# A change to a kernel

A Trainium2 kernel in raw Bass. Each change is traced through the code before it is run; then its result is given, and at the end why.

## The inputs

From the reference program:

~~~python
kernel_name = 'mk_flamingo_gated_d1_seqx_r4_b375f2'
~~~

The reference program's inputs, by name, type and shape:

~~~text
x: float32 [4, 512, 512]
ctx_1024: float32 [4, 512, 256]
g_xattn: float32 [1]
g_ffn: float32 [1]
L0_xattn_in_proj_w: float32 [512, 256]
L0_xattn_conv_w: float32 [512, 4]
L0_xattn_conv_b: float32 [512]
L0_xattn_x_proj_w: float32 [48, 512]
L0_xattn_dt_proj_w: float32 [512, 16]
L0_xattn_dt_proj_b: float32 [512]
L0_xattn_A_log: float32 [512, 16]
L0_xattn_D: float32 [512]
L0_ffn_W1: float32 [7, 512, 512]
L0_ffn_Wg: float32 [7, 512, 512]
L0_ffn_W2: float32 [7, 512, 512]
L0_ffn_Ws1: float32 [512, 512]
L0_ffn_Wsg: float32 [512, 512]
L0_ffn_Ws2: float32 [512, 512]
L0_ffn_gate_w: float32 [512, 7]
L0_ffn_gate_b: float32 [7]
L0_ffn_biases: float32 [7]
~~~

## The kernel

This version passes the check below. Parts that the changes do not touch are left out, as marked.

~~~python
from contextlib import ExitStack
import concourse.bass as bass
from concourse import mybir
F32 = mybir.dt.float32
F32R = mybir.dt.float32r
ALU = mybir.AluOpType
ACT = mybir.ActivationFunctionType
AX_X = mybir.AxisListType.X
P = 128
NAMES = ["x", "ctxT", "g_xattn", "g_ffn", "in_wT", "conv_w", "conv_b", "xproj_wT", "dt_wT", "dt_b", "A_log", "D",
         "W1", "Wg", "W2", "Ws1", "Wsg", "Ws2", "gate_w", "gate_b", "biases", "ident", "earlier"]
def gated_block(nc, t, out):
    NB, L, DI = t["x"].shape
    DM = t["ctxT"].shape[1]
    NE = t["W1"].shape[0]
    DS = t["A_log"].shape[1]
    DC = t["conv_w"].shape[1]
    DR = t["dt_wT"].shape[0]
    XP = DR + 2 * DS
    TOP_K = 3
    EPS = 1e-5
    T = DI // P
    KM = DM // P
    STEPS = NE + 1
    assert L == DI and t["W1"].shape[1:] == (DI, DI)
    assert DS == 16 and NE == 7 and NB >= 3
    xd_dram = nc.dram_tensor("xd_scratch", (NB, 2 * DS, L), F32, kind="Internal").ap()
    xin_dram = nc.dram_tensor("xin_scratch", (NB, P, T, L), F32, kind="Internal").ap()
    split_dram = nc.dram_tensor("split_scratch", (STEPS, 3, P, T, 2 * DI), F32, kind="Internal").ap()
    with ExitStack() as ctx:
        def sb(name, shape, dt=F32):
            return ctx.enter_context(nc.sbuf_tensor(name, shape, dt))
        def sem(name):
            return ctx.enter_context(nc.semaphore(name))
# ... lines 35 to 45 left out
        half_tgx = sb("half_tgx", [P, 1])
        diag_D = sb("diag_D", [P, T, P])
# ... lines 48 to 54 left out
        ident = sb("ident", [P, P])
        earlier = sb("earlier", [P, NE, NE])
# ... lines 57 to 59 left out
        y_rows = sb("y_rows", [P, T, DI])
        z2 = sb("z2", [P, T, L])
# ... lines 62 to 66 left out
        c_cols = sb("c_cols", [P, T, DS])
# ... lines 68 to 91 left out
        ps_h1 = [ctx.enter_context(nc.psum_tensor(f"ps_h1{i}", [P, L], F32)) for i in range(2)]
        ps_hg = ctx.enter_context(nc.psum_tensor("ps_hg", [P, L], F32))
        ps_y = [ctx.enter_context(nc.psum_tensor(f"ps_y{i}", [P, L], F32)) for i in range(3)]
        ps_mid = [ctx.enter_context(nc.psum_tensor(f"ps_mid{i}", [P, L], F32)) for i in range(2)]
        conv_ps = [ps_h1[0], ps_h1[1], ps_hg, ps_y[0]]
        staged = [acc[:, KM + i, :] for i in range(2)]
        const_ld = sem("const_ld")
        setup_v = sem("setup_v")
        setup_a = sem("setup_a")
# ... lines 101 to 107 left out
        warm = sem("warm")
        in_staged = sem("in_staged")
# ... lines 110 to 139 left out
        y_ready = sem("y_ready")
# ... lines 141 to 165 left out
        raw_ld = [raw_ld0, raw_ld1, raw_ld2]
        bc_ld = [bc_ld0, bc_ld1]
        RING = len(bc_ld)
        mid_done = [sem(f"mid_done{i}") for i in range(2)]
        mid_read = [sem(f"mid_read{i}") for i in range(2)]
        split_st = [[sem(f"split{n}_st{j}") for j in range(T)] for n in "1g2"]
        split_ld = [[sem(f"split{n}_ld{j}") for j in range(T)] for n in "1g2"]
        WARM_START, WARM_CONV, WARM_NORM = 9, 17, 29
        NCONST = 14
        def some(count):
            return not (isinstance(count, int) and count <= 0)
        def half(w, j, low):
            part = w_split[w][:, j, low * DI:(low + 1) * DI]
            return part.rearrange("p (k c) -> p k c", k=T) if w < 2 else part
        block = ctx.enter_context(nc.Block())
        def conv_in(m, et):
            return st[1][:, et, :] if some(m) else conv_ps[et][:]
        def bcast(a, n):
            return a.rearrange("(a n) -> a n", a=1).broadcast_to([P, n])
        FRONT = ["xproj", "init0", "dt0", "init1", "dt1", "ccols", "dt2", "init2", "dt3", "init3", "z0", "z1", "z2", "z3"]
        SUMS = len(FRONT)
        COLUMNS = SUMS + T * DS
        MID_FIRST = COLUMNS + T
        MID_TURN = MID_FIRST + 2
        assert MID_FIRST % 2 == 0 and MID_TURN % 2 == 0
        def mid(m, place):
            o = place + (2 if some(m) else 0)
            before = o // 2 + (MID_FIRST // 2 + MID_TURN // 2 * (m - 1) if some(m) else 0)
            return o % 2, before
        def taken(m, place):
            bank, before = mid(m, place)
            return mid_read[bank], before + 1
        def mid_router(b, place):
            return place, MID_FIRST // 2 + MID_TURN // 2 * b
        def front_place(name):
            return FRONT.index(name)
        def sum_place(n, i):
            return SUMS + T * n + i
        def column_place(i):
            return COLUMNS + i
        @block.sync
        def _(sp):
            small = [
# ... lines 209 to 221 left out
            def load_xin(m):
                sp.wait_ge(y_ready, T * m)
                sp.dma_start(st[1][:], xin_dram[bass.ds(m, 1)].rearrange("a p t l -> p (a t) l")).then_inc(xin_ld, 16)
            def load_x(m):
                if some(m):
                    sp.wait_ge(scan_done, 2 * DS * m)
                sp.dma_start(dA[1][:], t["x"][bass.ds(m, 1)].rearrange("a (i p) d -> p (a i) d", p=P)).then_inc(xz_ld, 16)
            def load_x_rows(m):
                sp.wait_ge(da_ready, T * DS * (m + 1))
                sp.dma_start(x_rows[:], t["x"][bass.ds(m, 1)].rearrange("a (i p) d -> p (a i) d", p=P)).then_inc(xres_ld, 16)
            def store_xd(m):
                sp.wait_ge(*taken(m, front_place("xproj")))
                sp.dma_start(xd_dram[bass.ds(m, 1)].rearrange("a r l -> (a r) l"), xdbl[DR:XP, :]).then_inc(xd_st, 16)
            def load_b(m, n):
                if n < RING:
                    sp.wait_ge(xd_st, 16 * (m + 1))
                else:
                    sp.wait_ge(bmul_done, 2 * (DS * m + n - RING + 1))
                src = xd_dram[bass.ds(m, 1)][:, bass.ds(n, 1), :].rearrange("a r l -> (a r) l").broadcast_to([P, L])
                sp.dma_start(b_all[n % RING][:], src).then_inc(bc_ld[n % RING], 16)
# ... lines 242 to 247 left out
            def load_up(step, e):
                load_matrix(0, "Ws1" if e is None else "W1", w1h, w1l, step, e)
                load_matrix(1, "Wsg" if e is None else "Wg", wgh, wgl, step, e)
            def load_down(step, e):
                load_matrix(2, "Ws2" if e is None else "W2", w2h, w2l, step, e)
# ... lines 253 to 258 left out
            def store_up(step, tiles=range(T)):
                for j in tiles:
                    store_part(0, step, j)
                    store_part(1, step, j)
            def store_down(step):
                for j in range(T):
                    store_part(2, step, j)
# ... lines 266 to 276 left out
            def fetch_up(b, e, tiles=range(T)):
                for j in tiles:
                    fetch_part(0, b, e, j)
                    fetch_part(1, b, e, j)
            def fetch_down(b, e):
                for j in range(T):
                    fetch_part(2, b, e, j)
# ... lines 284 to 368 left out
        def _(pe):
            def three_passes(out_, lhs, rhs, sides, first, last):
                for q, (a, c) in enumerate(sides):
                    mm = pe.matmul(out_, lhs[a], rhs[c], start=first and q == 0, stop=last and q == len(sides) - 1)
                return mm
            def keep_warm(count, bank):
                for _ in range(count):
                    pe.matmul(bank[:], gw_hi[:, 0, :], gw_hi[:].rearrange("p k e -> p (k e)"),
                              start=True, stop=True).then_inc(warm, 1)
            def in_proj(m, et):
                context = next_ctxT if m % 2 else ctxT
                if m == 0:
                    bank = conv_ps[et]
                else:
                    bank = ps_y[1 + et % 2]
                    if T * (m - 1) + et >= 2:
                        pe.wait_ge(in_staged, T * (m - 1) + et - 1)
                    if et == 0:
                        if m % 2:
                            pe.wait_ge(next_ctx_ld, 16 * ((m + 1) // 2))
                        else:
                            pe.wait_ge(ctx_ld, 16 * (m // 2 + 1))
                for k in range(KM):
                    mm = pe.matmul(bank[:], in_w[:, k, et * P:(et + 1) * P], context[:, k, :],
                                   start=k == 0, stop=k == KM - 1)
                mm.then_inc(inproj_done, 1)
            def mid_free(bank, before):
                if some(before):
                    pe.wait_ge(mid_read[bank], before)
            def front(m, *names):
                for name in names:
                    bank, before = mid(m, front_place(name))
                    ps, kind, i = ps_mid[bank], name.rstrip("0123"), int(name[-1]) if name[-1] in "0123" else 0
                    mid_free(bank, before)
                    if kind == "xproj":
                        for et in range(T):
                            pe.wait_ge(u_ready, T * m + et + 1)
                            mm = pe.matmul(ps[0:XP, :], xproj_w[:, et, :], u[:, et, :], start=et == 0, stop=et == T - 1)
                    elif kind == "init":
                        for et in range(T):
                            mm = pe.matmul(ps[:, et * P:(et + 1) * P], u[:, et, i * P:(i + 1) * P], diag_D[:, et, :],
                                           start=True, stop=True)
                    elif kind == "dt":
                        pe.wait_ge(*taken(m, front_place("xproj")))
                        mm = pe.matmul(ps[:], dt_w[:, i * P:(i + 1) * P], xdbl[0:DR, :], start=True, stop=True)
                    elif kind == "ccols":
                        pe.wait_ge(*taken(m, front_place("xproj")))
                        for i in range(T):
                            mm = pe.matmul(ps[:, i * DS:(i + 1) * DS], xdbl[0:XP, i * P:(i + 1) * P],
                                           ident[0:XP, XP - DS:XP], start=True, stop=True)
                    else:
                        pe.wait_ge(zn_ready, T * (m + 1))
                        for et in range(T):
                            mm = pe.transpose(ps[:, et * P:(et + 1) * P], dA[1][:, et, i * P:(i + 1) * P], ident[:])
                    mm.then_inc(mid_done[bank], 1)
            def state_to_rows(m, n, i):
                bank, before = mid(m, sum_place(n, i))
                pe.wait_ge(scan_done, 2 * (DS * m + n + 1))
                mid_free(bank, before)
                for et in range(T):
                    mm = pe.transpose(ps_mid[bank][:, et * P:(et + 1) * P], st[n % 2][:, et, i * P:(i + 1) * P], ident[:])
                mm.then_inc(mid_done[bank], 1)
            def x2_to_columns(m):
                for i in range(T):
                    bank, before = mid(m, column_place(i))
                    pe.wait_ge(x2_ready, T * m + i + 1)
                    mid_free(bank, before)
                    for k in range(T):
                        mm = pe.transpose(ps_mid[bank][:, k * P:(k + 1) * P], st[0][:, i, k * P:(k + 1) * P], ident[:])
                    mm.then_inc(mid_done[bank], 1)
            def router_columns(b):
                bank, before = mid_router(b, 0)
                mid_free(bank, before)
                for k in range(T):
                    mm = three_passes(ps_mid[bank][:], [gw_hi[:, k, :], gw_lo[:, k, :]], [x_hi[:, k, :], x_lo[:, k, :]],
                                      ((0, 0), (0, 1), (1, 0)), k == 0, k == T - 1)
                mm.then_inc(mid_done[bank], 1)
            def router_rows(b):
                bank, before = mid_router(b, 1)
                pe.wait_ge(mid_read[0], mid_router(b, 0)[1] + 1)
                mid_free(bank, before)
                for i in range(T):
# ... lines 451 to 489 left out
            def step_(step, between=lambda g: None, before_down=None):
                for j in range(T):
                    up(step, j)
                    between(2 * j)
                    gate(step, j)
                    between(2 * j + 1)
                if some(step):
                    pe.wait_ge(acc_done, T * step)
                down_high(step, (0, 1))
                between(2 * T)
                down_low(step, (0, 1))
                between(2 * T + 1)
                down_high(step, (2,))
                down_low(step, (2,))
                between(2 * T + 2)
                pe.wait_ge(acc_done, T * step + 1)
                down_high(step, (3,))
                down_low(step, (3,))
                between(2 * T + 3)
            def shared_step(b, m=None):
                def between(g):
                    if g == 1:
                        router_columns(b)
                    if g == 3:
                        router_rows(b)
                    if m is not None:
                        front(m, *{5: ("xproj", "init0"), 6: ("dt0", "init1"), 7: ("dt1", "ccols"), 8: ("dt2", "init2"),
                                   9: ("dt3", "init3"), 10: ("z0", "z1")}.get(g, ()))
                pe.wait_ge(*taken(b, column_place(T - 1)))
                step_(STEPS * b, between)
            def state_sums(m, first):
                def between(g):
                    n = first + g // T
                    if 0 <= n < DS:
                        state_to_rows(m, n, g % T)
                return between
            def batch(b, m):
                shared_step(b, m)
                step_(STEPS * b + 1, lambda g: front(m, *{4: ("z2",), 5: ("z3",)}.get(g, ())))
                for e in range(2, NE):
                    step_(STEPS * b + e, state_sums(m, 3 * (e - 2)))
                step_(STEPS * b + NE, state_sums(m, DS - 1))
                x2_to_columns(m)
# ... lines 533 to 541 left out
            pe.wait_ge(setup_v, 8)
            pe.wait_ge(setup_a, 2 + T)
            keep_warm(WARM_CONV, ps_mid[0])
            front(0, *FRONT)
            for n in range(DS):
                for i in range(T):
                    state_to_rows(0, n, i)
                if n < 2 * T:
                    in_proj(2 + n // T, n % T)
            keep_warm(WARM_NORM, ps_h1[0])
            x2_to_columns(0)
            batch(0, 1)
            with pe.Fori(1, NB - 1) as b:
# ... lines 555 to 559 left out
        def _(act):
# ... lines 561 to 569 left out
            def front_conv(m):
# ... lines 571 to 574 left out
                for et in range(T):
                    if not some(m):
                        act.wait_ge(inproj_done, et + 1)
                    act.activation(u[:, et, :], conv_in(m, et), ACT.Identity, bias=conv_b[:, et:et + 1],
                                   scale=conv_w[:, et, DC - 1:DC]).then_inc(tap0_done, 1)
            def front_tanh(m):
                if some(m):
                    act.wait_ge(scan_done, 2 * DS * m)
                for et in range(T):
                    act.wait_ge(conv_done, T * (DC - 1) * m + T * (DC - 2) + et + 1)
                    act.activation(dA[0][:, et, :], u[:, et, :], ACT.Tanh, scale=0.5).then_inc(ut_done, 1)
            def front_z(m, tiles):
                if some(m):
                    act.wait_ge(acc_done, T * (STEPS * (m - 1) + 1))
                for i in tiles:
                    bank, before = mid(m, front_place(f"z{i}"))
                    act.wait_ge(mid_done[bank], before + 1)
                    act.activation(z2[:, i, :], ps_mid[bank][:], ACT.Tanh, scale=0.5).then_inc(zt_ready, 1)
            def front_init(m, i):
                if i == 0 and some(m):
                    act.wait_ge(x1_ready, T * m)
                bank, before = mid(m, front_place(f"init{i}"))
                act.wait_ge(mid_done[bank], before + 1)
                act.activation(y_rows[:, i, :], ps_mid[bank][:], ACT.Copy).then_inc(mid_read[bank], 1)
            def front_xd(m):
                bank, before = mid(m, front_place("xproj"))
                act.wait_ge(mid_done[bank], before + 1)
                if some(m):
                    act.wait_ge(xd_st, 16 * m)
                act.activation(xdbl[:], ps_mid[bank][0:XP, :], ACT.Copy).then_inc(mid_read[bank], 1)
            def front_ccols(m):
                bank, before = mid(m, front_place("ccols"))
                act.wait_ge(mid_done[bank], before + 1)
                ps = ps_mid[bank][:, 0:T * DS].rearrange("p (t n) -> p t n", t=T)
                act.activation(c_cols[:], ps, ACT.Copy).then_inc(mid_read[bank], 1)
            def front_dt(m, et):
                if et == 0:
                    act.wait_ge(u_ready, T * (m + 1))
                bank, before = mid(m, front_place(f"dt{et}"))
                act.wait_ge(mid_done[bank], before + 1)
                act.activation(dA[0][:, et, :], ps_mid[bank][:], ACT.Abs, bias=dt_b[:, et:et + 1]).then_inc(dt_read, 1)
                act.activation(delta[:, et, :], ps_mid[bank][:], ACT.Relu, bias=dt_b[:, et:et + 1]).then_inc(mid_read[bank], 1)
                act.wait_ge(dt_read, T * m + et + 1)
                act.activation(dA[0][:, et, :], dA[0][:, et, :], ACT.Exp, scale=-1.0).then_inc(e_ready, 1)
            def front_ln(m, tiles):
                if 0 in tiles:
                    if some(m):
                        act.wait_ge(xh_ready, T * m)
                for et in tiles:
                    act.wait_ge(e_ready, T * m + et + 1)
                    act.activation(st[0][:, et, :], dA[0][:, et, :], ACT.Ln, bias=ones[:, 0:1]).then_inc(ln_ready, 1)
            def decay(m, n, et):
                odd = n % 2
                if et == 0:
                    act.wait_ge(zero_done, 2 * m + 1 + odd)
                if et % 2 == 0 and some(DS * m + n - 1):
                    act.wait_ge(scan_done, 2 * (DS * m + n - 2) + et // 2 + 1)
                act.activation(dA[odd][:, et, 1:L], delta[:, et, 1:L], ACT.Exp,
                               scale=neg_A[:, et, n:n + 1]).then_inc(da_ready, 1)
            def decays(m, first, last):
                for q in range(first, last):
                    if q < T * DS:
                        decay(m, q // T, q % T)
            def stage(m, et):
                bank, q = ps_y[1 + et % 2], T * (m - 1) + et
                if q >= 2:
                    act.wait_ge(xin_st[et % 2], 16 * (q // 2))
                act.wait_ge(inproj_done, T * m + et + 1)
                act.activation(staged[et % 2], bank[:], ACT.Copy).then_inc(in_staged, 1)
                act.wait_ge(in_staged, q + 1)
                act.dma_start(xin_dram[m][:, et, :], staged[et % 2]).then_inc(xin_st[et % 2], 16)
            def x_high(m):
                for i in range(T):
                    bank, before = mid(m, column_place(i))
                    act.wait_ge(mid_done[bank], before + 1)
                    ps = ps_mid[bank][:].rearrange("p (k l) -> p k l", k=T)
                    act.activation(x_hi[:, :, i * P:(i + 1) * P], ps, ACT.Copy).then_inc(xh_ready, 1)
            def router_exp(b):
                act.wait_ge(r_sub, b + 1)
                act.activation(probs[:], logits[:], ACT.Exp).then_inc(r_exp, 1)
            def router_columns(b):
                bank, before = mid_router(b, 0)
                act.wait_ge(mid_done[bank], before + 1)
                act.wait_ge(xd_st, 16 * (b + 1))
                act.activation(logits_T[:], ps_mid[bank][0:NE, :], ACT.Copy).then_inc(mid_read[bank], 1)
            def router_rows(b):
                bank, before = mid_router(b, 1)
                act.wait_ge(mid_done[bank], before + 1)
                if some(b):
                    act.wait_ge(r_exp, b)
# ... lines 665 to 688 left out
            def split_down(step, tiles=range(T)):
                for j in tiles:
                    split_hi(step, 2, w2h, j)
            def down(step):
                act.wait_ge(y_done, T * (step + 1))
                split_down(step + 1)
            def first_round(step):
                return isinstance(step, int) and step < STEPS
            def shared_step(b, m=None):
                def between(j):
                    if j == 3 and m is not None:
                        front_dt(m, 0)
                        front_init(m, 1)
# ... lines 702 to 723 left out
            def routed_step(step, after=None):
                up(step, None, first_round(step + 1), after)
                if first_round(step + 1):
                    down(step)
            def batch(b, m):
                def first_routed(j):
                    if j == 0:
                        router_exp(b)
                        front_z(m, (0, 1))
                    if j == 1:
                        decays(m, 0, 2)
                    if j == 2:
                        front_z(m, (2, 3))
                        decays(m, 2, T)
                    if j == 3:
                        decays(m, T, 2 * T)
                front_conv(m)
                if some(b):
                    store_out(b - 1)
                x_high(b)
                shared_step(b, m)
                routed_step(STEPS * b + 1, first_routed)
                for e in range(2, NE):
                    ahead = T * (3 * (e - 2) + 2)
                    routed_step(STEPS * b + e, lambda j: decays(m, ahead + 3 * j, ahead + 3 * (j + 1)))
                routed_step(STEPS * b + NE)
            def store_out(b):
                act.wait_ge(acc_done, T * STEPS * (b + 1))
                act.dma_start(out[bass.ds(b, 1)].rearrange("a (i p) d -> p (a i) d", p=P), acc[:]).then_inc(out_st, 16)
# ... lines 753 to 762 left out
            for et in range(T):
                act.activation(diag_D[:, et, :], ident[:], ACT.Copy, scale=half_D[:, et:et + 1]).then_inc(setup_a, 1)
            for et in range(T - 1):
                stage(1, et)
            front_tanh(0)
            stage(1, T - 1)
            front_xd(0)
            front_init(0, 0)
            front_dt(0, 0)
            front_init(0, 1)
            front_dt(0, 1)
            front_ccols(0)
            for et in range(2, T):
                front_dt(0, et)
                front_init(0, et)
            front_ln(0, range(T))
            decays(0, 0, T)
            front_z(0, range(T))
            decays(0, T, 2 * T)
            split_down(0)
            for n in range(2, DS):
                decays(0, T * n, T * (n + 1))
                if 0 <= n - 3 < 2 * T:
                    stage(2 + (n - 3) // T, (n - 3) % T)
            batch(0, 1)
            with act.Fori(1, NB - 1) as b:
                batch(b, b + 1)
# ... lines 790 to 796 left out
        def _(dve):
# ... lines 798 to 815 left out
            def mean_and_var(m, stat_done, var_done):
                dve.wait_ge(stat_done, T * (m + 1))
                dve.memset(pause[:], 0.0)
                for i in range(T):
                    last = dve.bn_aggr(mv[:, i, :], bn[:, i, :])
                last.then_inc(mv_done, 1)
                dve.wait_ge(mv_done, 2 * m + (1 if stat_done is zstat else 2))
                dve.tensor_scalar(var_eps[:], mv[:, :, 1], EPS, None, ALU.add).then_inc(var_done, 1)
            def front_z_stats(m, tiles):
                dve.wait_ge(xz_ld, 16 * (m + 1))
                for i in tiles:
                    dve.bn_stats(bn[:, i, :], dA[1][:, i, :]).then_inc(zstat, 1)
            def front_zn(m):
                dve.wait_ge(zrstd, m + 1)
                for i in range(T):
                    dve.tensor_scalar(dA[1][:, i, :], dA[1][:, i, :], mv[:, i, 0:1], rstd[:, i:i + 1],
                                      ALU.subtract, ALU.mult).then_inc(zn_ready, 1)
            def front_z2(m, tiles):
                for i in tiles:
                    bank, before = mid(m, front_place(f"z{i}"))
                    dve.wait_ge(zt_ready, T * m + i + 1)
                    dve.scalar_tensor_tensor(out=z2[:, i, :], in0=z2[:, i, :], scalar=1.0, in1=ps_mid[bank][:],
                                             op0=ALU.add, op1=ALU.mult).then_inc(mid_read[bank], 1)
            def front_zero(m, odd):
                if odd:
                    dve.wait_ge(zero_done, 2 * m + 1)
                else:
                    dve.wait_ge(delta_ready, T * (m + 1))
                dve.memset(dA[odd][:, :, 0:1], 0.0).then_inc(zero_done, 1)
            def front_carry(m, tiles):
# ... lines 846 to 851 left out
                                             op0=ALU.add, op1=ALU.subtract).then_inc(carry2, 1)
                for et in tiles:
                    dve.wait_ge(carry2, T * m + et + 1)
                    dve.wait_ge(*taken(m, front_place(f"dt{et}")))
                    dve.tensor_tensor(delta[:, et, :], delta[:, et, :], st[1][:, et, :], ALU.subtract).then_inc(carry3, 1)
            def front_delta(m):
                for et in range(T):
                    dve.wait_ge(ln_ready, T * m + et + 1)
                    dve.wait_ge(carry3, T * m + et + 1)
                    dve.tensor_tensor(delta[:, et, :], delta[:, et, :], st[0][:, et, :], ALU.add).then_inc(delta_ready, 1)
                front_zero(m, 0)
            def front_du(m):
                dve.wait_ge(delta_ready, T * (m + 1))
                dve.wait_ge(*taken(m, front_place("init3")))
                dve.wait_ge(*taken(m, front_place("xproj")))
                dve.scalar_tensor_tensor(out=u[:], in0=delta[:], scalar=0.5, in1=u[:],
                                         op0=ALU.mult, op1=ALU.mult).then_inc(du_ready, 1)
            def bmul(m, n, h):
                N, odd = DS * m + n, n % 2
                two = slice(2 * h, 2 * h + 2)
                if h == 0:
                    dve.wait_ge(bc_ld[odd], 16 * (DS // RING * m + n // RING + 1))
                    dve.wait_ge(du_ready, m + 1)
                dve.tensor_tensor(st[odd][:, two], u[:, two],
                                  b_all[odd][:].rearrange("p (a l) -> p a l", a=1).broadcast_to([P, 2, L]),
                                  ALU.mult).then_inc(bmul_done, 1)
            def scan(m, n, h):
                N, odd = DS * m + n, n % 2
                dve.wait_ge(bmul_done, 2 * N + h + 1)
                dve.wait_ge(da_ready, T * N + 2 * h + 2)
                flat = [v[odd][:, 2 * h:2 * h + 2].rearrange("p t l -> p (t l)") for v in (dA, st)]
                dve.tensor_tensor_scan(flat[1], flat[0], flat[1], 0.0, ALU.mult, ALU.add).then_inc(scan_done, 1)
            def sum_rows(m, n, i):
                bank, before = mid(m, sum_place(n, i))
                dve.wait_ge(mid_done[bank], before + 1)
                dve.scalar_tensor_tensor(out=y_rows[:, i, :], in0=ps_mid[bank][:], scalar=c_cols[:, i, n:n + 1],
                                         in1=y_rows[:, i, :], op0=ALU.mult, op1=ALU.add).then_inc(mid_read[bank], 1)
            def slot(m, n, r):
                if r == 0:
                    if n >= 2:
                        sum_rows(m, n - 2, T - 1)
                elif 1 <= n <= DS:
                    sum_rows(m, n - 1, r - 1)
                if n < DS:
                    (bmul if r % 2 == 0 else scan)(m, n, r // 2)
            def make_y(m, tiles):
                for i in tiles:
                    bank, before = mid(m, sum_place(DS - 1, i))
                    dve.wait_ge(mid_read[bank], before + 1)
                    dve.scalar_tensor_tensor(out=y_rows[:, i, :], in0=y_rows[:, i, :], scalar=half_tgx[:, 0:1],
                                             in1=z2[:, i, :], op0=ALU.mult, op1=ALU.mult).then_inc(y_ready, 1)
            def residual(m, tiles):
                dve.wait_ge(xres_ld, 16 * (m + 1))
                for i in tiles:
                    dve.wait_ge(y_ready, T * m + i + 1)
                    dve.tensor_tensor(x1[:, i, :], y_rows[:, i, :], x_rows[:, i, :], ALU.add).then_inc(x1_ready, 1)
                for i in tiles:
                    dve.wait_ge(x1_ready, T * m + i + 1)
                    dve.bn_stats(bn[:, i, :], x1[:, i, :]).then_inc(x2stat, 1)
            def make_x2(m):
                dve.wait_ge(x2rstd, m + 1)
                for i in range(T):
                    dve.tensor_scalar(st[0][:, i, :], x1[:, i, :], mv[:, i, 0:1], rstd[:, i:i + 1],
                                      ALU.subtract, ALU.mult).then_inc(x2_ready, 1)
            def x_low(m):
                for i in range(T):
                    bank, before = mid(m, column_place(i))
                    dve.wait_ge(xh_ready, T * m + i + 1)
                    cols = slice(i * P, (i + 1) * P)
                    dve.tensor_tensor(x_lo[:, :, cols], ps_mid[bank][:].rearrange("p (k l) -> p k l", k=T),
                                      x_hi[:, :, cols].bitcast(F32), ALU.subtract).then_inc(mid_read[bank], 1)
            def router(m, part):
                links = 12
# ... lines 925 to 930 left out
                def over(v):
                    return v.rearrange("p (t a) -> p t a", a=1).broadcast_to([P, T, NE])
# ... lines 933 to 967 left out
            def step_(step, e, between=lambda p: None):
                def add_out(i):
                    dve.wait_ge(y_done, T * step + i + 1)
                    if e is None:
                        scale, before = half_tgf[:, 0:1], x1
                    else:
                        dve.wait_ge(acc_done, T * step + i)
                        scale, before = coef[:, i, bass.ds(e, 1)], acc
                    dve.scalar_tensor_tensor(out=acc[:, i, :], in0=ps_y[i % 3][:], scalar=scale, in1=before[:, i, :],
                                             op0=ALU.mult, op1=ALU.add).then_inc(acc_done, 1)
                for j in range(T):
                    dve.wait_ge(t_done, T * step + j + 1)
                    dve.scalar_tensor_tensor(out=h_tmp[j % 2][:], in0=h_tmp[j % 2][:], scalar=1.0, in1=ps_h1[j % 2][:],
                                             op0=ALU.add, op1=ALU.mult).then_inc(m_done, 1)
                    between(2 * j)
                    dve.wait_ge(m_done, T * step + j + 1)
                    dve.wait_ge(hg_done, T * step + j + 1)
                    dve.tensor_tensor(h_tmp[j % 2][:], h_tmp[j % 2][:], ps_hg[:], ALU.mult).then_inc(h_made, 1)
                    between(2 * j + 1)
                between(2 * T)
                add_out(0)
                between(2 * T + 1)
                add_out(1)
                between(2 * T + 2)
                add_out(2)
                between(2 * T + 3)
                add_out(3)
# ... lines 995 to 1008 left out
            dve.tensor_scalar(neg_A[:], neg_A[:], -1.0, None, ALU.mult).then_inc(setup_v, 1)
            dve.tensor_scalar(half_tgx[:], gate_tanh[:, 0:1], 0.5, None, ALU.mult).then_inc(setup_v, 1)
            dve.wait_ge(setup_v, 8)
            front_conv(0, between=lambda q: q > 0 and front_z_stats(0, {1: (0,), 2: (1,), 3: (2, 3)}[q]))
# ... lines 1013 to 1023 left out
            front_z2(0, (2, 3))
            front_zero(0, 1)
            scan(0, 0, 1)
            for n in range(1, DS + 1):
                for r in range(T):
                    slot(0, n, r)
            slot(0, DS + 1, 0)
            make_y(0, range(T))
            residual(0, range(T))
            mean_and_var(0, x2stat, x2var)
            make_x2(0)
            def batch(b, m):
                front_conv(m, range(DC - 2))
                x_low(b)
                def shared(p):
                    if p == 0:
                        front_conv(m, (DC - 2,))
                    if p == 1:
                        front_silu(m)
                    if p == 2:
                        front_z_stats(m, range(T))
                    if p == 3:
                        mean_and_var(m, zstat, zvar)
                    if p == 5:
                        front_zn(m)
                    if p == 8:
                        front_carry(m, (0, 1))
                    if p == 10:
                        front_carry(m, (2, 3))
                    if p == 11:
                        front_delta(m)
                        front_du(m)
                def first_routed(p):
                    if p == 1:
                        router(b, 0)
                    if p == 3:
                        front_z2(m, (0, 1))
                    if p == 5:
                        router(b, 1)
                    if p == 7:
                        front_z2(m, (2, 3))
                        front_zero(m, 1)
                    if p >= 2 * T:
                        slot(m, 0, p % T)
                def last(p):
                    slot(m, DS + p // T, p % T) if p <= T else None
                    if p == T:
                        make_y(m, (0, 1))
                    if p == T + 1:
                        make_y(m, (2, 3))
                    if p == T + 2:
                        residual(m, (0, 1))
                    if p == T + 3:
                        residual(m, (2, 3))
                    if p == 2 * T:
                        mean_and_var(m, x2stat, x2var)
                    if p == 2 * T + 1:
                        make_x2(m)
                step_(STEPS * b, None, shared)
                step_(STEPS * b + 1, 0, first_routed)
                for e in range(2, NE):
                    step_(STEPS * b + e, e - 1, lambda p: slot(m, 3 * (e - 2) + 1 + p // T, p % T))
                step_(STEPS * b + NE, NE - 1, last)
# ... lines 1087 to 1097 left out
            def power(sem_var, sem_rstd, m):
                pool.wait_ge(sem_var, m + 1)
                pool.tensor_tensor(rstd[:], var_eps[:], minus_half[:], ALU.pow).then_inc(sem_rstd, 1)
# ... lines 1101 to 1105 left out
            def h_low(step, j):
                pool.wait_ge(hh_ready, T * step + j + 1)
                pool.tensor_tensor(h_lo[:, j, :], h_tmp[j % 2][:], h_hi[:, j, :].bitcast(F32),
                                   ALU.subtract).then_inc(hl_ready, 1)
# ... lines 1110 to 1114 left out
            def split_down(step, tiles=range(T)):
                for j in tiles:
                    pool.wait_ge(w2h, T * step + j + 1)
                    pool.tensor_tensor(half(2, j, 1), w_raw[2][:, j], half(2, j, 0).bitcast(F32),
                                       ALU.subtract).then_inc(w2l, 1)
            def step_(step, split=False, between=lambda j: None):
                for j in range(T):
                    if split:
                        split_up(step + 1, j)
                    h_low(step, j)
                    if split:
                        split_gate(step + 1, j)
                    between(j)
                if split:
                    split_down(step + 1)
            def batch(b, m):
                split = isinstance(b, int) and b == 0
                step_(STEPS * b, split, lambda j: power(zvar, zrstd, m) if j == 1 else None)
                if split:
                    for e in range(1, NE):
                        step_(STEPS * b + e, split)
                else:
                    with pool.Fori(1, NE) as e:
                        step_(STEPS * b + e)
                step_(STEPS * b + NE)
                power(x2var, x2rstd, m)
                pool.wait_ge(out_st, 16 * (b + 1))
            def part_of(w, j):
                return (slice(None), slice(None), slice(j * P, (j + 1) * P)) if w < 2 else (slice(None), j)
# ... lines 1144 to 1164 left out
def kernel(**inputs):
# ... lines 1166 to 1170 left out
    def columns(v):
        return v.reshape(-1, P).T
# ... lines 1173 to 1182 left out
    for name in NAMES:
        a = np.ascontiguousarray(arrays[name])
        fed[f"in_{name}_dram"] = a
        args[name] = nc.dram_tensor(f"in_{name}_dram", a.shape, mybir.dt.from_np(a.dtype), kind="ExternalInput").ap()
    out = nc.dram_tensor("out_dram", g["x"].shape, F32, kind="ExternalOutput").ap()
# ... lines 1188 to 1190 left out
~~~

## The check

Each version is built for the chip and then run in the instruction-level simulator with its race detector on. The run must end, and the outputs must be finite and agree with the reference within bounds. A version can fail by a data race, a semaphore race, a deadlock, NaN or inf, wrong values, a read of memory that it has not written, or a refusal by the build. The simulator fills memory that was never written with NaN and refuses most reads of bytes that still belong to an earlier tile.

## Change 1, to the kernel above

~~~diff
--- before.py
+++ after.py
@@ -94,6 +94,7 @@
         ps_y = [ctx.enter_context(nc.psum_tensor(f"ps_y{i}", [P, L], F32)) for i in range(3)]
         ps_mid = [ctx.enter_context(nc.psum_tensor(f"ps_mid{i}", [P, L], F32)) for i in range(2)]
         conv_ps = [ps_h1[0], ps_h1[1], ps_hg, ps_y[0]]
+        first_y = conv_ps
         staged = [acc[:, KM + i, :] for i in range(2)]
         const_ld = sem("const_ld")
         setup_v = sem("setup_v")
@@ -166,6 +167,8 @@
         raw_ld = [raw_ld0, raw_ld1, raw_ld2]
         bc_ld = [bc_ld0, bc_ld1]
         RING = len(bc_ld)
+        init_done = sem("init_done")
+        first_sum = sem("first_sum")
         mid_done = [sem(f"mid_done{i}") for i in range(2)]
         mid_read = [sem(f"mid_read{i}") for i in range(2)]
         split_st = [[sem(f"split{n}_st{j}") for j in range(T)] for n in "1g2"]
@@ -183,10 +186,9 @@
         def bcast(a, n):
             return a.rearrange("(a n) -> a n", a=1).broadcast_to([P, n])
         FRONT = ["xproj", "init0", "dt0", "init1", "dt1", "ccols", "dt2", "init2", "dt3", "init3", "z0", "z1", "z2", "z3"]
-        SUMS = len(FRONT)
-        COLUMNS = SUMS + T * DS
-        MID_FIRST = COLUMNS + T
-        MID_TURN = MID_FIRST + 2
+        FIRST_FRONT = [name for name in FRONT if not name.startswith("init")]
+        MID_FIRST = len(FIRST_FRONT) + T * DS + T
+        MID_TURN = len(FRONT) + T * DS + T + 2
         assert MID_FIRST % 2 == 0 and MID_TURN % 2 == 0
         def mid(m, place):
             o = place + (2 if some(m) else 0)
@@ -197,12 +199,14 @@
             return mid_read[bank], before + 1
         def mid_router(b, place):
             return place, MID_FIRST // 2 + MID_TURN // 2 * b
-        def front_place(name):
-            return FRONT.index(name)
-        def sum_place(n, i):
-            return SUMS + T * n + i
-        def column_place(i):
-            return COLUMNS + i
+        def front_names(m):
+            return FRONT if some(m) else FIRST_FRONT
+        def front_place(m, name):
+            return front_names(m).index(name)
+        def sum_place(m, n, i):
+            return len(front_names(m)) + T * n + i
+        def column_place(m, i):
+            return len(front_names(m)) + T * DS + i
         @block.sync
         def _(sp):
             small = [
@@ -230,7 +234,7 @@
                 sp.wait_ge(da_ready, T * DS * (m + 1))
                 sp.dma_start(x_rows[:], t["x"][bass.ds(m, 1)].rearrange("a (i p) d -> p (a i) d", p=P)).then_inc(xres_ld, 16)
             def store_xd(m):
-                sp.wait_ge(*taken(m, front_place("xproj")))
+                sp.wait_ge(*taken(m, front_place(m, "xproj")))
                 sp.dma_start(xd_dram[bass.ds(m, 1)].rearrange("a r l -> (a r) l"), xdbl[DR:XP, :]).then_inc(xd_st, 16)
             def load_b(m, n):
                 if n < RING:
@@ -397,7 +401,7 @@
                     pe.wait_ge(mid_read[bank], before)
             def front(m, *names):
                 for name in names:
-                    bank, before = mid(m, front_place(name))
+                    bank, before = mid(m, front_place(m, name))
                     ps, kind, i = ps_mid[bank], name.rstrip("0123"), int(name[-1]) if name[-1] in "0123" else 0
                     mid_free(bank, before)
                     if kind == "xproj":
@@ -409,10 +413,10 @@
                             mm = pe.matmul(ps[:, et * P:(et + 1) * P], u[:, et, i * P:(i + 1) * P], diag_D[:, et, :],
                                            start=True, stop=True)
                     elif kind == "dt":
-                        pe.wait_ge(*taken(m, front_place("xproj")))
+                        pe.wait_ge(*taken(m, front_place(m, "xproj")))
                         mm = pe.matmul(ps[:], dt_w[:, i * P:(i + 1) * P], xdbl[0:DR, :], start=True, stop=True)
                     elif kind == "ccols":
-                        pe.wait_ge(*taken(m, front_place("xproj")))
+                        pe.wait_ge(*taken(m, front_place(m, "xproj")))
                         for i in range(T):
                             mm = pe.matmul(ps[:, i * DS:(i + 1) * DS], xdbl[0:XP, i * P:(i + 1) * P],
                                            ident[0:XP, XP - DS:XP], start=True, stop=True)
@@ -421,8 +425,16 @@
                         for et in range(T):
                             mm = pe.transpose(ps[:, et * P:(et + 1) * P], dA[1][:, et, i * P:(i + 1) * P], ident[:])
                     mm.then_inc(mid_done[bank], 1)
+            def first_init(i):
+                for et in range(T):
+                    mm = pe.matmul(first_y[i][:, et * P:(et + 1) * P], u[:, et, i * P:(i + 1) * P], diag_D[:, et, :],
+                                   start=et == 0, stop=False)
+                mm.then_inc(init_done, 1)
+            def first_add(n, i):
+                pe.wait_ge(*taken(0, sum_place(0, n, i)))
+                pe.matmul(first_y[i][:], ident[:], y_rows[:, i, :], start=False, stop=n == DS - 1).then_inc(first_sum, 1)
             def state_to_rows(m, n, i):
-                bank, before = mid(m, sum_place(n, i))
+                bank, before = mid(m, sum_place(m, n, i))
                 pe.wait_ge(scan_done, 2 * (DS * m + n + 1))
                 mid_free(bank, before)
                 for et in range(T):
@@ -430,7 +442,7 @@
                 mm.then_inc(mid_done[bank], 1)
             def x2_to_columns(m):
                 for i in range(T):
-                    bank, before = mid(m, column_place(i))
+                    bank, before = mid(m, column_place(m, i))
                     pe.wait_ge(x2_ready, T * m + i + 1)
                     mid_free(bank, before)
                     for k in range(T):
@@ -515,7 +527,7 @@
                     if m is not None:
                         front(m, *{5: ("xproj", "init0"), 6: ("dt0", "init1"), 7: ("dt1", "ccols"), 8: ("dt2", "init2"),
                                    9: ("dt3", "init3"), 10: ("z0", "z1")}.get(g, ()))
-                pe.wait_ge(*taken(b, column_place(T - 1)))
+                pe.wait_ge(*taken(b, column_place(b, T - 1)))
                 step_(STEPS * b, between)
             def state_sums(m, first):
                 def between(g):
@@ -542,10 +554,16 @@
             pe.wait_ge(setup_v, 8)
             pe.wait_ge(setup_a, 2 + T)
             keep_warm(WARM_CONV, ps_mid[0])
-            front(0, *FRONT)
+            front(0, "xproj")
+            for i in range(T):
+                first_init(i)
+            front(0, *FIRST_FRONT[1:])
             for n in range(DS):
-                for i in range(T):
+                state_to_rows(0, n, 0)
+                for i in range(1, T):
                     state_to_rows(0, n, i)
+                    first_add(n, i - 1)
+                first_add(n, T - 1)
                 if n < 2 * T:
                     in_proj(2 + n // T, n % T)
             keep_warm(WARM_NORM, ps_h1[0])
@@ -587,30 +605,30 @@
                 if some(m):
                     act.wait_ge(acc_done, T * (STEPS * (m - 1) + 1))
                 for i in tiles:
-                    bank, before = mid(m, front_place(f"z{i}"))
+                    bank, before = mid(m, front_place(m, f"z{i}"))
                     act.wait_ge(mid_done[bank], before + 1)
                     act.activation(z2[:, i, :], ps_mid[bank][:], ACT.Tanh, scale=0.5).then_inc(zt_ready, 1)
             def front_init(m, i):
                 if i == 0 and some(m):
                     act.wait_ge(x1_ready, T * m)
-                bank, before = mid(m, front_place(f"init{i}"))
+                bank, before = mid(m, front_place(m, f"init{i}"))
                 act.wait_ge(mid_done[bank], before + 1)
                 act.activation(y_rows[:, i, :], ps_mid[bank][:], ACT.Copy).then_inc(mid_read[bank], 1)
             def front_xd(m):
-                bank, before = mid(m, front_place("xproj"))
+                bank, before = mid(m, front_place(m, "xproj"))
                 act.wait_ge(mid_done[bank], before + 1)
                 if some(m):
                     act.wait_ge(xd_st, 16 * m)
                 act.activation(xdbl[:], ps_mid[bank][0:XP, :], ACT.Copy).then_inc(mid_read[bank], 1)
             def front_ccols(m):
-                bank, before = mid(m, front_place("ccols"))
+                bank, before = mid(m, front_place(m, "ccols"))
                 act.wait_ge(mid_done[bank], before + 1)
                 ps = ps_mid[bank][:, 0:T * DS].rearrange("p (t n) -> p t n", t=T)
                 act.activation(c_cols[:], ps, ACT.Copy).then_inc(mid_read[bank], 1)
             def front_dt(m, et):
                 if et == 0:
                     act.wait_ge(u_ready, T * (m + 1))
-                bank, before = mid(m, front_place(f"dt{et}"))
+                bank, before = mid(m, front_place(m, f"dt{et}"))
                 act.wait_ge(mid_done[bank], before + 1)
                 act.activation(dA[0][:, et, :], ps_mid[bank][:], ACT.Abs, bias=dt_b[:, et:et + 1]).then_inc(dt_read, 1)
                 act.activation(delta[:, et, :], ps_mid[bank][:], ACT.Relu, bias=dt_b[:, et:et + 1]).then_inc(mid_read[bank], 1)
@@ -635,6 +653,12 @@
                 for q in range(first, last):
                     if q < T * DS:
                         decay(m, q // T, q % T)
+            def first_scale(n, i):
+                bank, before = mid(0, sum_place(0, n, i))
+                if n:
+                    act.wait_ge(first_sum, T * (n - 1) + i + 1)
+                act.wait_ge(mid_done[bank], before + 1)
+                act.activation(y_rows[:, i, :], ps_mid[bank][:], ACT.Copy, scale=c_cols[:, i, n:n + 1]).then_inc(mid_read[bank], 1)
             def stage(m, et):
                 bank, q = ps_y[1 + et % 2], T * (m - 1) + et
                 if q >= 2:
@@ -645,7 +669,7 @@
                 act.dma_start(xin_dram[m][:, et, :], staged[et % 2]).then_inc(xin_st[et % 2], 16)
             def x_high(m):
                 for i in range(T):
-                    bank, before = mid(m, column_place(i))
+                    bank, before = mid(m, column_place(m, i))
                     act.wait_ge(mid_done[bank], before + 1)
                     ps = ps_mid[bank][:].rearrange("p (k l) -> p k l", k=T)
                     act.activation(x_hi[:, :, i * P:(i + 1) * P], ps, ACT.Copy).then_inc(xh_ready, 1)
@@ -767,23 +791,23 @@
             front_tanh(0)
             stage(1, T - 1)
             front_xd(0)
-            front_init(0, 0)
             front_dt(0, 0)
-            front_init(0, 1)
             front_dt(0, 1)
             front_ccols(0)
             for et in range(2, T):
                 front_dt(0, et)
-                front_init(0, et)
             front_ln(0, range(T))
             decays(0, 0, T)
             front_z(0, range(T))
             decays(0, T, 2 * T)
             split_down(0)
-            for n in range(2, DS):
-                decays(0, T * n, T * (n + 1))
-                if 0 <= n - 3 < 2 * T:
-                    stage(2 + (n - 3) // T, (n - 3) % T)
+            for n in range(DS):
+                decays(0, T * (n + 2), T * (n + 2) + 2)
+                for i in range(T):
+                    first_scale(n, i)
+                decays(0, T * (n + 2) + 2, T * (n + 3))
+                if 0 <= n - 1 < 2 * T:
+                    stage(2 + (n - 1) // T, (n - 1) % T)
             batch(0, 1)
             with act.Fori(1, NB - 1) as b:
                 batch(b, b + 1)
@@ -832,7 +856,7 @@
                                       ALU.subtract, ALU.mult).then_inc(zn_ready, 1)
             def front_z2(m, tiles):
                 for i in tiles:
-                    bank, before = mid(m, front_place(f"z{i}"))
+                    bank, before = mid(m, front_place(m, f"z{i}"))
                     dve.wait_ge(zt_ready, T * m + i + 1)
                     dve.scalar_tensor_tensor(out=z2[:, i, :], in0=z2[:, i, :], scalar=1.0, in1=ps_mid[bank][:],
                                              op0=ALU.add, op1=ALU.mult).then_inc(mid_read[bank], 1)
@@ -852,7 +876,7 @@
                                              op0=ALU.add, op1=ALU.subtract).then_inc(carry2, 1)
                 for et in tiles:
                     dve.wait_ge(carry2, T * m + et + 1)
-                    dve.wait_ge(*taken(m, front_place(f"dt{et}")))
+                    dve.wait_ge(*taken(m, front_place(m, f"dt{et}")))
                     dve.tensor_tensor(delta[:, et, :], delta[:, et, :], st[1][:, et, :], ALU.subtract).then_inc(carry3, 1)
             def front_delta(m):
                 for et in range(T):
@@ -862,8 +886,11 @@
                 front_zero(m, 0)
             def front_du(m):
                 dve.wait_ge(delta_ready, T * (m + 1))
-                dve.wait_ge(*taken(m, front_place("init3")))
-                dve.wait_ge(*taken(m, front_place("xproj")))
+                if some(m):
+                    dve.wait_ge(*taken(m, front_place(m, "init3")))
+                else:
+                    dve.wait_ge(init_done, T)
+                dve.wait_ge(*taken(m, front_place(m, "xproj")))
                 dve.scalar_tensor_tensor(out=u[:], in0=delta[:], scalar=0.5, in1=u[:],
                                          op0=ALU.mult, op1=ALU.mult).then_inc(du_ready, 1)
             def bmul(m, n, h):
@@ -882,7 +909,7 @@
                 flat = [v[odd][:, 2 * h:2 * h + 2].rearrange("p t l -> p (t l)") for v in (dA, st)]
                 dve.tensor_tensor_scan(flat[1], flat[0], flat[1], 0.0, ALU.mult, ALU.add).then_inc(scan_done, 1)
             def sum_rows(m, n, i):
-                bank, before = mid(m, sum_place(n, i))
+                bank, before = mid(m, sum_place(m, n, i))
                 dve.wait_ge(mid_done[bank], before + 1)
                 dve.scalar_tensor_tensor(out=y_rows[:, i, :], in0=ps_mid[bank][:], scalar=c_cols[:, i, n:n + 1],
                                          in1=y_rows[:, i, :], op0=ALU.mult, op1=ALU.add).then_inc(mid_read[bank], 1)
@@ -894,9 +921,14 @@
                     sum_rows(m, n - 1, r - 1)
                 if n < DS:
                     (bmul if r % 2 == 0 else scan)(m, n, r // 2)
+            def first_make_y():
+                for i in range(T):
+                    dve.wait_ge(first_sum, T * (DS - 1) + i + 1)
+                    dve.scalar_tensor_tensor(out=y_rows[:, i, :], in0=first_y[i][:], scalar=half_tgx[:, 0:1],
+                                             in1=z2[:, i, :], op0=ALU.mult, op1=ALU.mult).then_inc(y_ready, 1)
             def make_y(m, tiles):
                 for i in tiles:
-                    bank, before = mid(m, sum_place(DS - 1, i))
+                    bank, before = mid(m, sum_place(m, DS - 1, i))
                     dve.wait_ge(mid_read[bank], before + 1)
                     dve.scalar_tensor_tensor(out=y_rows[:, i, :], in0=y_rows[:, i, :], scalar=half_tgx[:, 0:1],
                                              in1=z2[:, i, :], op0=ALU.mult, op1=ALU.mult).then_inc(y_ready, 1)
@@ -915,7 +947,7 @@
                                       ALU.subtract, ALU.mult).then_inc(x2_ready, 1)
             def x_low(m):
                 for i in range(T):
-                    bank, before = mid(m, column_place(i))
+                    bank, before = mid(m, column_place(m, i))
                     dve.wait_ge(xh_ready, T * m + i + 1)
                     cols = slice(i * P, (i + 1) * P)
                     dve.tensor_tensor(x_lo[:, :, cols], ps_mid[bank][:].rearrange("p (k l) -> p k l", k=T),
@@ -1024,11 +1056,15 @@
             front_z2(0, (2, 3))
             front_zero(0, 1)
             scan(0, 0, 1)
-            for n in range(1, DS + 1):
-                for r in range(T):
-                    slot(0, n, r)
-            slot(0, DS + 1, 0)
-            make_y(0, range(T))
+            for n in range(1, DS):
+                if n >= 2:
+                    bank, before = mid(0, sum_place(0, n - 2, T - 1))
+                    dve.wait_ge(mid_done[bank], before + 1)
+                for h in range(2):
+                    bmul(0, n, h)
+                for h in range(2):
+                    scan(0, n, h)
+            first_make_y()
             residual(0, range(T))
             mean_and_var(0, x2stat, x2var)
             make_x2(0)
~~~

### Trace

1. Hunks, in the diff's order.
- `first_y = conv_ps` aliases ps_h1[0], ps_h1[1], ps_hg, ps_y[0].
- New semaphores init_done and first_sum.
- Turn-0 places on ps_mid drop the four inits; place functions take m.
- store_xd, front, state_to_rows, x2_to_columns and shared_step use the new places.
- PE gains first_init and first_add, writing first_y and reading u, diag_D, ident, y_rows.
- The PE main sequence calls them, with `keep_warm(WARM_NORM, ps_h1[0])` kept as context.
- ACT gains first_scale (ps_mid to y_rows, scaled by c_cols), loses front_init for m = 0, and has a reordered decay/stage loop.
- DVE: front_du waits init_done; the turn-0 slot loop becomes bmul/scan; first_make_y reads first_y.

2. Place counts. FIRST_FRONT has 10 names: xproj, dt0, dt1, ccols, dt2, dt3, z0..z3. MID_FIRST = 10 + 64 + 4 = 78 and MID_TURN = 14 + 64 + 4 + 2 = 84. Both are even, so the assert holds. The old values were 82 and 84, the first differing by exactly the four removed inits. Router places for b = 0 are bank 0 and bank 1 with before = 39, which is the 78 uses split over two banks. For m = 1, place 0 has o = 2, before = 1 + 39 = 40, right after the router's use. ACT's order dt0, dt1, ccols, dt2, dt3 matches the places. Counts close.

3. Does first_init overwrite convolution data still being read? It follows `front(0, "xproj")`, where `pe.wait_ge(u_ready, T * m + et + 1)` runs for et = 0..3. The increments of u_ready are in front_silu, left out; the printed front_tanh waits for the last conv_done count per tile before producing the tanh for it. Nothing printed contradicts all taps being read before u_ready reaches 4. diag_D is covered by `pe.wait_ge(setup_a, 2 + T)`.

4. Do the accumulation bits work? For bank i, et = 0 has start=True: the whole bank's bits clear and columns 0..127 are written. For et = 1..3, start=False on disjoint columns finds clear bits and overwrites, setting them. The Trainium skill's page on PSUM states this behaviour. first_add then adds over all 512 columns, with bits set everywhere. Nothing else should start a group in these banks before the sum is read. in_proj for m = 2, 3 uses `ps_y[1 + et % 2]`, namely ps_y[1] and ps_y[2], so ps_y[0] is untouched. Operands are legal: ident [128,128] and y_rows [128,512] from SBUF, fp32 output of one bank.

5. The y_rows handshake. first_scale(0, i) needs no earlier add; first_scale(n, i) waits first_sum >= 4(n-1)+i+1. For n = 1, i = 0 that is 1, which is first_add(0, 0); for n = 7, i = 2 it is 27; for n = 15, i = 3 it is 60. first_add waits `taken(0, sum_place(0, n, i))`, which is the scale's mid_read increment. Places run 10..73. Place 10 has bank 0 and needs mid_read[0] >= 5; places 0, 2, 4, 6, 8 supply five. Place 73 has bank 1 and needs 36, also supplied. Both directions are ordered.

6. Is c_cols visible to first_scale on ACT itself? ccols is place 3, the second use of bank 1. PE issues z1, place 7, only after mid_read[1] >= 3, which includes the ccols read. The later state_to_rows increments mid_done, on which first_scale waits. The order closes through PE.

7. Can ACT and PE block each other? At n = 0 ACT decays q = 8, 9 first, needing scan_done >= 1, then q = 10, 11 after four scales, needing 2. Scans of n = 0 need da_ready 2 and 4, already given by `decays(0, 0, T)`. At n = 1 ACT stages (2, 0), waiting inproj_done 9, issued by PE at the end of its n = 0. PE at n = 2 issues in_proj(2, 2), q = 6, needing in_staged >= 5, given by ACT's n = 1. At n = 8 ACT stages (3, 3), and PE issued that at n = 7. The final iterations' decays beyond q = 63 are filtered by `if q < T * DS`. No cycle.

8. st reuse on DVE. For n = 2 the added wait is mid_done for sum_place(0, 0, 3) = 13, the last transpose of st[0] for state 0. MATMULs complete in program order, so the earlier transposes are done too. For n = 15 the wait covers state 13. bmul(n, 0), bmul(n, 1), scan(n, 0), scan(n, 1) keep their waits. front_du's `dve.wait_ge(init_done, T)` protects u from being overwritten before first_init reads it.

9. Who writes first_y before first_make_y reads it? DVE for i = 0 waits first_sum >= 4·15 + 1 = 61 and reads `first_y[0]`, which is ps_h1[0]. For i = 1, 2, 3 it waits 62, 63, 64. On PE, n = 15 runs state(15,0), state(15,1), add(15,0), state(15,2), add(15,1), state(15,3), add(15,2), add(15,3). There is no in_proj since 15 >= 8. Next comes `keep_warm(WARM_NORM, ps_h1[0])`: 29 matmuls with start=True whose output is `bank[:]`, the bank of first_y[0].

10. Does anything make keep_warm wait for DVE's read? Its printed body has only the matmul and `.then_inc(warm, 1)`. The last wait before it is first_add(15, 3)'s `taken`, increment 36 of mid_read[1], made by ACT's scale. That chain depends on first_scale and the transposes, not on first_make_y. The DVE read announces itself through y_ready, which PE reaches only indirectly via `pe.wait_ge(x2_ready, ...)` in x2_to_columns, after keep_warm. So the read of ps_h1[0] and the write by keep_warm are unordered.

11. Is the timing a saviour? The read may well begin while PE and ACT finish tiles 1..3, so the value could survive, but no semaphore enforces it. The PSUM page also says that TensorE writing and VectorE reading one bank and quadrant together is a collision. In the passing code ps_h1[0] held only long-consumed conv input at this point, so keep_warm was harmless; the alias makes the bank live.

12. The remaining banks are safe: ps_h1[1], ps_hg and ps_y[0] are next written in step 0, after x2_to_columns and the column waits, which follow first_make_y through x1, x2stat and x2_ready. st[0] is rewritten by make_x2 after first_sum 64, following the last transposes.

13. Forecast: the counts, bits and handshakes hold. The first fault is the unordered pair on ps_h1[0], between first_make_y's read for i = 0 and the unchanged warming matmuls. It exists on every schedule as a missing order, while corrupted values depend on timing. A data race is expected.

Verdict before the run: it fails with a data race (chance of passing: 4 in 100).

### Result

The version failed with a data race.

~~~text
PsumBankConflict: PSUM bank conflict (core 0): PE WRITE(ps_h10) and the earlier DVE READ(ps_h10) both use PSUM bank 0, partitions 0-31, and nothing orders them: the earlier instruction is DVE instruction #129 and engine PE is only synchronized with DVE instructions through #128.
Prior Instruction I-9058 : DVE TensorScalarPtr wait:S[first_sum]>=61 out=[dt.float32@y_rows_set:[[2048, 128], [1, 512]]] in=[dt.float32@ps_h10_set:[[512, 128], [1, 512]], dt.float32@half_tgx_set:[[1, 128], [1, 1]], dt.float32@z2_set:[[2048, 128], [1, 512]]] op0=AluOpType.mult reverse0=False op1=AluOpType.mult reverse1=False apply_transpose=False is_tensor_scalar_addr=False is_scalar_tensor_tensor=True is_tensor_tensor_scan=False negate_second_output=False  update:S[y_ready]++1
Current Instruction I-1857 :  PE Matmult out=[dt.float32@ps_h10_set:[[512, 128], [1, 512]]] in=[dt.float32r@gw_hi_set:[[512, 128], [1, 512]], dt.float32r@gw_hi_set:[[512, 128], [1, 128]]] start_tensor_calc=True stop_tensor_calc=True tile_size=(128, 128) tile_position=(0, 0)  update:S[warm]++1
~~~

## Trying a fix

Step 10 found it: the unordered write is a `keep_warm(WARM_NORM, ps_h1[0])` matmul and the read is `first_make_y`, DVE instruction #129 waiting for `first_sum` 61. `ps_mid[0]` is already free there: `first_add(15, 2)` waits for `mid_read[0]` 37, its last reader.

~~~diff
--- before.py
+++ after.py
@@ -567,5 +567,5 @@
                 if n < 2 * T:
                     in_proj(2 + n // T, n % T)
-            keep_warm(WARM_NORM, ps_h1[0])
+            keep_warm(WARM_NORM, ps_mid[0])
             x2_to_columns(0)
             batch(0, 1)
~~~

The warming matmuls leave the live sum alone and write a bank whose reads, through place 72, PE has awaited. Place 74, the first column transpose, follows in PE order and overwrites it before any reader is released. No `mid_done` or `mid_read` count moves. The remaining risk is a fault hidden behind this stop, in the later batches or in the numbers; the handshakes recounted in steps 5 and 12 make that small. Chance of passing: 90 in 100.

The patched version passed the check.

The run confirms that the warming writes can go to `ps_mid[0]` with no order added, though the patched version was not run on a chip. This cures the fault: the live sum is no longer overwritten, and its reader needs no new wait. All 29 matmuls stay, and no overlap or part of the change is given up.

## Why change 1 failed

An accumulation's sum in a PSUM bank is live until its last read, and a matmul that is not part of it and writes over it, with `start=True` or without, must be ordered after that read. The alias `first_y = conv_ps` extended that life; the warming call did not follow.

Before the change, the bank held only convolution input, consumed long before, while y_rows took the sum.

On a chip, the Trainium skill's PSUM page says, a TensorE write and a VectorE read of one bank and quadrant at once raise an error and can return wrong data.

The trace in hindsight. Steps 9 and 10 decided it, and the run of the patched version agrees: moving the warming writes off that bank is enough.

One count is false, and one pair is loosely placed. Step 5, right after naming `first_add`'s `taken`, says "needs mid_read[0] >= 5" and, for place 73, "needs 36". Those are the `mid_free` values, true for the transposes into these places; `taken` returns `before + 1`, so `first_add` waits for 6 and 37. Step 10 is false where it says, of `taken`, "increment 36 of mid_read[1]"; it is the 37th. Neither affects the finding, and the patch's own count, 37 on `mid_read[0]` for place 72, is right.

Step 3 leans on front_silu, and step 12 on the bodies of the step's matmul helpers, such as `up` and `gate`; these are left out. The passing run settles the doubts over bits, handshakes and deadlock in the simulator.

To carry over. When a change gives a scratch PSUM bank a longer life through an alias, search the unchanged code for every access under the old name, warming matmuls included, and find what orders each one before the new use begins or after its last read.
